# Graph attention network forward pass over a batch of graphs

A Trainium2 kernel in raw Bass, and a series of changes to it. Each change is traced through the code, then its result is given.

The kernel takes two graphs per turn of a hardware loop and runs both through the interleaved list `STEPS`; every engine's stream walks that list in the same order. The tensor engine writes numbered groups into a ring of four PSUM banks, counts each in `s_mm`, and reuses a bank only after Scalar or Vector has read it and counted `s_free` of that bank. `readout`, `product` and `done` turn a step's key and the turn number `it` into a semaphore threshold, so the counts run on across turns. Pool does masks, rstd and bias adds; Scalar does PSUM copies, exponentials and Gelu; Vector does reductions, scaling and normalisation. Vector orders its own dependent instructions with `link` on `s_dve`, and Sync loads each turn's inputs and stores `X[u]` under `s_store[u]`.

## The inputs

The reference program's inputs, by name, type and shape:

~~~text
x: float32 [16, 512, 256]
adj: int32 [16, 512, 512]
L0_gnn_W1: float32 [256, 512]
L0_gnn_att_src1: float32 [4, 128]
L0_gnn_att_dst1: float32 [4, 128]
L0_gnn_b1: float32 [512]
L0_gnn_W2: float32 [512, 256]
L0_gnn_att_src2: float32 [1, 256]
L0_gnn_att_dst2: float32 [1, 256]
L0_gnn_b2: float32 [256]
L1_gnn_attn_w: float32 [3, 512]
L1_gnn_attn_b: float32 [3]
L1_gnn_W1: float32 [3, 256, 1024]
L1_gnn_b1: float32 [3, 1024]
L1_gnn_W2: float32 [3, 1024, 256]
L1_gnn_b2: float32 [3, 256]
L1_gnn_g1: float32 [3, 256]
L1_gnn_beta1: float32 [3, 256]
L1_gnn_g2: float32 [3, 256]
L1_gnn_beta2: float32 [3, 256]
L2_gnn_attn_w_src: float32 [256]
L2_gnn_attn_w_dst: float32 [256]
L2_gnn_attn_b: float32 [1]
L3_gnn_W: float32 [256, 256]
L3_gnn_b: float32 [256]
L3_gnn_attn: float32 [256, 256]
~~~

## The kernel

This version passes the check below.

~~~python
from contextlib import ExitStack
import concourse.bass as bass
from concourse import mybir
ALU = mybir.AluOpType
ACT = mybir.ActivationFunctionType
F32 = mybir.dt.float32
BF16 = mybir.dt.bfloat16
I32 = mybir.dt.int32
P = 128
UNITS = 2
BANKS = 4
BIG = 1e30
SLOPE = 0.2
EPS = 1e-5
HEADS = 4
ATT_L1, ATT_L2 = HEADS + 1, HEADS + 4
def steps_of(u):
    s = [("load", u, 0), ("mask", u, 0), ("norm", u, 0), ("turn", u, 0), ("proj1", u, 0), ("max", u, 0)]
    for h in range(HEADS):
        s.append(("weights", u, h))
        if h + 1 < HEADS:
            s.append(("max", u, h + 1))
        s.append(("gather", u, h))
    s += [("elu", u, 0), ("turn1", u, 0), ("proj2", u, 0)]
    s += [("max", u, HEADS), ("weights", u, HEADS), ("gather", u, HEADS)]
    s.append(("norm", u, 1))
    for l in range(3):
        a = ATT_L1 + l
        s += [("score", u, l), ("max", u, a), ("weights", u, a), ("gather", u, a), ("affine", u, 2 * l),
              ("turn", u, 1 + l), ("ffn", u, l), ("affine", u, 2 * l + 1)]
    s += [("resid", u, 0), ("norm", u, 2), ("score", u, 3)]
    s += [("max", u, ATT_L2), ("weights", u, ATT_L2), ("gather", u, ATT_L2)]
    s += [("norm", u, 3), ("turn", u, 4), ("dotproj", u, 0), ("dotscore", u, 0), ("dotturn", u, 0),
          ("dotout", u, 0), ("store", u, 0)]
    return s
def interleave():
    lists = [steps_of(u) for u in range(UNITS)]
    return [s for group in zip(*lists) for s in group]
STEPS = interleave()
def plan(T, KC, FC):
    groups, marks = [], {}
    def mark(name, *keys):
        marks.setdefault(name, []).extend(keys)
    for name, u, n in STEPS:
        if name == "mask":
            mark("edges", u)
            mark("masks", u)
            groups += [("maskT", u, c) for c in range(T)]
        elif name == "norm":
            mark("moments", (u, "n", n))
            mark("rstd", (u, "n", n))
            mark("normed", (u, n))
            if n == 0:
                mark("xbias", u)
        elif name == "affine":
            mark("moments", (u, "a", n))
            mark("rstd", (u, "a", n))
            mark("layered", (u, n))
        elif name == "turn":
            groups += [("turn", u, n, c) for c in range(KC)]
            if 1 <= n <= 3:
                mark("hbias", (u, n - 1))
        elif name == "proj1":
            groups += [("cols1", u)] + [("values1", u, t) for t in range(T)]
            mark("ones1", u)
        elif name == "proj2":
            groups += [("cols2", u)] + [("values2", u, t) for t in range(T)]
        elif name == "score":
            mark("cols", (u, n))
        elif name == "max":
            groups.append(("arow", u, n))
            mark("shift", (u, n))
        elif name == "weights":
            mark("rows", (u, n, 2), (u, n, 1))
            for t in range(T):
                mark("low", (u, n, t))
                mark("high", (u, n, t))
                mark("masked", (u, n, t))
                mark("exp", (u, n, t))
        elif name == "gather":
            groups += [("gather", u, n, t) for t in range(T)]
        elif name == "elu":
            mark("elu_exp", *[(u, t) for t in range(T)])
            mark("elu", *[(u, t) for t in range(T)])
        elif name == "turn1":
            groups += [("turn1", u, c) for c in range(T)]
        elif name == "ffn":
            groups += [("up", u, n, f) for f in range(FC)] + [("down", u, n, t) for t in range(T)]
        elif name == "resid":
            mark("summed", u)
        elif name == "dotproj":
            groups += [("hT", u, c) for c in range(KC)] + [("h", u, t) for t in range(T)]
            groups += [("haT", u, c) for c in range(KC)]
        elif name == "dotscore":
            groups += [("dots", u, t) for t in range(T)]
            mark("dotmax", u)
            mark("dotexp", u)
        elif name == "dotturn":
            groups += [("probT", u, t) for t in range(T)]
        elif name == "dotout":
            groups += [("dotout", u, t) for t in range(T)]
            mark("out_exp", *[(u, t) for t in range(T)])
            mark("out", u)
    return groups, marks
def gnn_kernel(nc, x, adj, w1, as1, ad1, b1, w2, as2, ad2, b2, aw, ab, fw1, fb1, fw2, fb2, g1, be1, g2, be2,
               sw, dw, sb2, w3t, b3, attn3, b3_by_part, out):
    B, N, D = x.shape
    T = N // P
    KC = D // P
    HF = w1.shape[1] // HEADS
    D1 = HEADS * HF
    LAYERS, _, FF = fw1.shape
    FC = FF // P
    TURNS = B // UNITS
    assert HF == P and D1 == N and T == HEADS and FC == 2 * T
    groups, marks = plan(T, KC, FC)
    group_at = {g: i for i, g in enumerate(groups)}
    mark_at = {name: {k: i for i, k in enumerate(keys)} for name, keys in marks.items()}
    uses_of_bank = [len(range(b, len(groups), BANKS)) for b in range(BANKS)]
    with ExitStack() as ctx:
        def sb(name, shape, dt=F32):
            return ctx.enter_context(nc.sbuf_tensor(name, shape, dt))
        def sem(name):
            return ctx.enter_context(nc.semaphore(name))
        W1 = sb("W1", [P, KC, D1])
        W2 = sb("W2", [P, T, D])
        FW1 = sb("FW1", [P, LAYERS, KC, FF])
        FW2 = sb("FW2", [P, LAYERS, FC, D])
        W3T = sb("W3T", [P, KC, D])
        A3 = sb("A3", [P, KC, D])
        b1row = sb("b1row", [P, D1])
        b2row = sb("b2row", [P, D])
        g_row = sb("g_row", [P, 2 * LAYERS, D])
        be_row = sb("be_row", [P, 2 * LAYERS, D])
        fb2row = sb("fb2row", [P, LAYERS, D])
        s_row = sb("s_row", [P, LAYERS + 1, 2, D])
        s_bias = sb("s_bias", [P, LAYERS + 1])
        b3row = sb("b3row", [P, D])
        fb1col = sb("fb1col", [P, LAYERS, FC])
        b3col = sb("b3col", [P, KC])
        wa1 = sb("wa1", [P, KC, 2 * HEADS])
        wa2 = sb("wa2", [P, T, 2])
        ident = sb("ident", [P, P])
        identb = sb("identb", [P, P], BF16)
        offdiag = sb("offdiag", [P, P], BF16)
        c_eps = sb("c_eps", [P, T])
        c_neg1 = sb("c_neg1", [P, T])
        c_half = sb("c_half", [P, T])
        gate = sb("gate", [P, 64])
        junk = sb("junk", [P, T, N], BF16)
        edges = sb("edges", [P, T, N], I32)
        def per_unit(name, shape, dt=F32):
            return [sb(f"{name}{u}", shape, dt) for u in range(UNITS)]
        X = per_unit("X", [P, T, D])
        HX = per_unit("HX", [P, T, D + 1])
        HT = per_unit("HT", [P, KC, N])
        M3 = per_unit("M3", [P, T, N], BF16)
        MN = per_unit("MN", [P, T, N], BF16)
        MT = per_unit("MT", [P, T, N], BF16)
        LOW = per_unit("LOW", [P, 2, N])
        Z = per_unit("Z", [P, T, N])
        G = per_unit("G", [P, T, N])
        V1 = per_unit("V1", [P, T, HEADS * (HF + 1)])
        ab1 = per_unit("ab1", [P, T, 2 * HEADS])
        ab2 = per_unit("ab2", [P, T, 2])
        cols = per_unit("cols", [P, 2, 5, T])
        a_low = per_unit("a_low", [P, 2, T])
        stats = per_unit("stats", [P, T, 6])
        mv = per_unit("mv", [P, T, 2])
        norm_c = per_unit("norm_c", [P, 4, T])
        rden = per_unit("rden", [P, T])
        dmax = per_unit("dmax", [P, 4, T])
        dden = per_unit("dden", [P, T])
        ring = [ctx.enter_context(nc.psum_tensor(f"ring{b}", [P, N], F32)) for b in range(BANKS)]
        row_hi = [ctx.enter_context(nc.psum_tensor(f"row_hi{u}", [P, N], F32)) for u in range(UNITS)]
        row_lo = [ctx.enter_context(nc.psum_tensor(f"row_lo{u}", [P, N], F32)) for u in range(UNITS)]
        s_w = sem("weights_loaded")
        s_const = sem("constants_set")
        s_fold = sem("score_weights_folded")
        s_x = [sem(f"x_loaded{u}") for u in range(UNITS)]
        s_adj = sem("adj_loaded")
        s_store = [sem(f"stored{u}") for u in range(UNITS)]
        s_mm = sem("product_done")
        s_free = [sem(f"bank_read{b}") for b in range(BANKS)]
        s_dve = sem("vector_step")
        s_pool = sem("pool_step")
        S = {name: sem(f"{name}_done") for name in marks}
        SEED = 1
        def bank(key):
            return ring[group_at[key] % BANKS]
        def freed(key):
            return s_free[group_at[key] % BANKS]
        def product(it, key):
            return it * len(groups) + group_at[key] + 1
        def readout(it, key):
            g = group_at[key]
            return SEED + it * uses_of_bank[g % BANKS] + g // BANKS + 1
        def done(it, name, key):
            return (SEED if name == "edges" else 0) + it * len(marks[name]) + mark_at[name][key] + 1
        def V1h(u, t, h):
            return V1[u][:, t, h * (HF + 1):(h + 1) * (HF + 1)]
        def H1T(u, c):
            return V1[u][:, :, :].rearrange("p t n -> p (t n)")[:, c * N:(c + 1) * N]
        def hidden(u, f):
            return G[u][:, f, :] if f < T else H1T(u, f - T)
        def R1(u, t):
            return G[u][:, :, :].rearrange("p t n -> p (t n)")[:, t * D:(t + 1) * D]
        def a_cols(u, n):
            return ab1[u][:, :, n] if n < HEADS else ab2[u][:, :, 0]
        def b_cols(u, n):
            return ab1[u][:, :, HEADS + n] if n < HEADS else ab2[u][:, :, 1]
        def masks(u, n):
            return (MN[u], MT[u]) if n <= HEADS else (MT[u], MN[u])
        def values(u, n, t):
            return V1h(u, t, n) if n < HEADS else HX[u][:, t, :]
        nodes = "b (t p) d -> b p t d"
        x_v, adj_v, out_v = (a.rearrange(nodes, p=P) for a in (x, adj, out))
        block = ctx.enter_context(nc.Block())
        loads = [
            (W1[:, :, :], w1.rearrange("(k p) n -> p k n", p=P)),
            (W2[:, :, :], w2.rearrange("(k p) n -> p k n", p=P)),
            (W3T[:, :, :], w3t.rearrange("(k p) n -> p k n", p=P)),
            (A3[:, :, :], attn3.rearrange("(k p) n -> p k n", p=P)),
            (b1row[:, :], b1.partition_broadcast(P)),
            (b2row[:, :], b2.partition_broadcast(P)),
            (b3row[:, :], b3.partition_broadcast(P)),
            (fb1col[:, :, :], fb1),
            (b3col[:, :], b3_by_part),
            (fb2row[:, :, :], fb2.partition_broadcast(P)),
            (s_row[:, LAYERS, 0, :], dw.partition_broadcast(P)),
            (s_row[:, LAYERS, 1, :], sw.partition_broadcast(P)),
            (s_bias[:, 0:LAYERS], ab.partition_broadcast(P)),
            (s_bias[:, LAYERS:LAYERS + 1], sb2.partition_broadcast(P)),
            (G[0][:, 0, :], as1.rearrange("h f -> (h f)").partition_broadcast(P)),
            (G[0][:, 1, :], ad1.rearrange("h f -> (h f)").partition_broadcast(P)),
            (G[0][:, 2, 0:D], as2.rearrange("h f -> (h f)").partition_broadcast(P)),
            (G[0][:, 2, D:2 * D], ad2.rearrange("h f -> (h f)").partition_broadcast(P)),
        ]
        for l in range(LAYERS):
            loads += [
                (FW1[:, l, :, :], fw1[l].rearrange("(k p) n -> p k n", p=P)),
                (FW2[:, l, :, :], fw2[l].rearrange("(k p) n -> p k n", p=P)),
                (g_row[:, 2 * l, :], g1[l].partition_broadcast(P)),
                (g_row[:, 2 * l + 1, :], g2[l].partition_broadcast(P)),
                (be_row[:, 2 * l, :], be1[l].partition_broadcast(P)),
                (be_row[:, 2 * l + 1, :], be2[l].partition_broadcast(P)),
                (s_row[:, l, 1, :], aw[l, 0:D].partition_broadcast(P)),
                (s_row[:, l, 0, :], aw[l, D:2 * D].partition_broadcast(P)),
            ]
        @block.sync
        def _(sp):
            for free in s_free:
                sp.sem_inc(free, SEED)
            sp.sem_inc(S["edges"], SEED)
            for u in range(UNITS):
                sp.sem_inc(s_store[u], 16 * SEED)
            for dst, src in loads:
                sp.dma_start(dst, src).then_inc(s_w, 16)
            with sp.Fori(0, TURNS) as it:
                for name, u, n in STEPS:
                    if name == "load":
                        sp.wait_ge(s_store[u], 16 * SEED + it * 16)
                        sp.dma_start(X[u][:, :, :], x_v[it * UNITS + u]).then_inc(s_x[u], 16)
                        sp.wait_ge(S["edges"], SEED + it * UNITS + u)
                        sp.dma_start(edges[:, :, :], adj_v[it * UNITS + u]).then_inc(s_adj, 16)
                    elif name == "store":
                        sp.wait_ge(S["out"], done(it, "out", u))
                        sp.dma_start(out_v[it * UNITS + u], X[u][:, :, :]).then_inc(s_store[u], 16)
            for u in range(UNITS):
                sp.wait_ge(s_store[u], 16 * SEED + 16 * TURNS)
        @block.gpsimd
        def _(pool):
            pool.memset(ident[:, :], 0.0)
            pool.memset(identb[:, :], 0.0)
            pool.memset(offdiag[:, :], 1.0)
            pool.memset(c_eps[:, :], EPS)
            pool.memset(c_neg1[:, :], -1.0)
            for u in range(UNITS):
                pool.memset(HX[u][:, :, D:D + 1], 1.0)
            pool.memset(c_half[:, :], -0.5).then_inc(s_const, 1)
            pool.wait_ge(s_const, 1)
            for m, v in ((ident, 1.0), (identb, 1.0), (offdiag, 0.0)):
                pool.affine_select(out=m[:, :], in_=m[:, :], compare_op=ALU.not_equal, fill=v, base=0,
                                   pattern=[[-1, P]], channel_multiplier=1).then_inc(s_const, 1)
            pool.wait_ge(s_const, 4)
            pool.wait_ge(s_w, 16 * len(loads))
            links = [0]
            with pool.Fori(0, TURNS) as it:
                def link(ins):
                    links[0] += 1
                    ins.then_inc(s_pool, 1)
                    pool.wait_ge(s_pool, it * POOL_LINKS + links[0])
                POOL_LINKS = UNITS * (1 + 2 * (4 + 2 * LAYERS))
                for name, u, n in STEPS:
                    if name == "mask":
                        pool.wait_ge(S["edges"], done(it, "edges", u))
                        for t in range(T):
                            d = MN[u][:, t, t * P:(t + 1) * P]
                            pool.tensor_tensor(d, d, offdiag[:, :], ALU.mult)
                        for t in range(T):
                            pool.wait_ge(freed(("maskT", u, t)), readout(it, ("maskT", u, t)))
                            d = MT[u][:, t, t * P:(t + 1) * P]
                            ins = pool.tensor_tensor(d, d, offdiag[:, :], ALU.mult)
                        ins.then_inc(S["masks"], 1)
                    elif name in ("norm", "affine"):
                        key = (u, name[0], n)
                        pool.wait_ge(S["moments"], done(it, "moments", key))
                        c = norm_c[u]
                        pool.tensor_tensor(c[:, 2, :], mv[u][:, :, 0], c_neg1[:, :], ALU.mult)
                        link(pool.tensor_tensor(c[:, 0, :], mv[u][:, :, 1], c_eps[:, :], ALU.add))
                        link(pool.tensor_tensor(c[:, 1, :], c[:, 0, :], c_half[:, :], ALU.pow))
                        pool.tensor_tensor(c[:, 3, :], c[:, 2, :], c[:, 1, :], ALU.mult).then_inc(S["rstd"], 1)
                        if name == "norm" and n == 0:
                            pool.wait_ge(S["normed"], done(it, "normed", (u, 0)))
                            for t in range(T):
                                ins = pool.tensor_tensor(X[u][:, t, :], X[u][:, t, :], b2row[:, :], ALU.add)
                            ins.then_inc(S["xbias"], 1)
                    elif name == "proj1":
                        ones = V1[u][:, :, :].rearrange("p t (h f) -> p t h f", h=HEADS)[:, :, :, HF]
                        pool.memset(ones, 1.0).then_inc(S["ones1"], 1)
                    elif name == "turn" and 1 <= n <= LAYERS:
                        pool.wait_ge(s_mm, product(it, ("turn", u, n, KC - 1)))
                        for t in range(T):
                            ins = pool.tensor_tensor(HX[u][:, t, 0:D], HX[u][:, t, 0:D], fb2row[:, n - 1, :],
                                                     ALU.add)
                        ins.then_inc(S["hbias"], 1)
                    elif name == "weights":
                        for t in range(T):
                            pool.wait_ge(S["high"], done(it, "high", (u, n, t)))
                            pool.tensor_tensor(Z[u][:, t, :], Z[u][:, t, :], masks(u, n)[0][:, t, :],
                                               ALU.add).then_inc(S["masked"], 1)
                    elif name == "resid":
                        pool.wait_ge(S["layered"], done(it, "layered", (u, 2 * LAYERS - 1)))
                        link(pool.tensor_tensor(X[u][:, 0:T // 2, :], X[u][:, 0:T // 2, :],
                                                HX[u][:, 0:T // 2, 0:D], ALU.add))
                        pool.tensor_tensor(X[u][:, T // 2:T, :], X[u][:, T // 2:T, :],
                                           HX[u][:, T // 2:T, 0:D], ALU.add).then_inc(S["summed"], 1)
                assert links[0] == POOL_LINKS, links[0]
        @block.scalar
        def _(act):
            act.wait_ge(s_w, 16 * len(loads))
            with act.Fori(0, TURNS) as it:
                def read(dst, src_of, key, func=ACT.Copy, **kw):
                    act.wait_ge(s_mm, product(it, key))
                    act.activation(dst, src_of(bank(key)), func, **kw).then_inc(freed(key), 1)
                for name, u, n in STEPS:
                    if name == "mask":
                        for c in range(T):
                            read(MT[u][:, c, :], lambda b: b[:, :].bitcast(BF16)[:, 0:N], ("maskT", u, c))
                    elif name == "norm":
                        act.wait_ge(S["rstd"], done(it, "rstd", (u, "n", n)))
                        for t in range(T):
                            ins = act.activation(HX[u][:, t, 0:D], X[u][:, t, :], ACT.Relu,
                                                 bias=norm_c[u][:, 3, t:t + 1], scale=norm_c[u][:, 1, t:t + 1])
                        ins.then_inc(S["normed"], 1)
                    elif name == "turn":
                        for c in range(KC):
                            read(HT[u][:, c, :], lambda b: b[:, :], ("turn", u, n, c))
                    elif name == "proj1":
                        act.wait_ge(S["ones1"], done(it, "ones1", u))
                        for t in range(T):
                            v = V1[u][:, t, :].rearrange("p (h f) -> p h f", h=HEADS)[:, :, 0:HF]
                            read(v, lambda b: b[:, :].rearrange("p (h f) -> p h f", h=HEADS), ("values1", u, t))
                    elif name == "proj2":
                        for t in range(T):
                            read(HX[u][:, t, 0:D], lambda b: b[:, 0:D], ("values2", u, t))
                    elif name == "weights":
                        def low(t):
                            if t == 0:
                                act.wait_ge(S["rows"], done(it, "rows", (u, n, 2)))
                            if t >= 2:
                                act.wait_ge(S["high"], done(it, "high", (u, n, t - 2)))
                            act.activation(LOW[u][:, t % 2, :], row_lo[u][:, :], ACT.Identity,
                                           bias=a_low[u][:, n % 2, t:t + 1]).then_inc(S["low"], 1)
                        def exp(t):
                            act.wait_ge(S["masked"], done(it, "masked", (u, n, t)))
                            act.activation(Z[u][:, t, :], Z[u][:, t, :], ACT.Exp).then_inc(S["exp"], 1)
                        low(0)
                        low(1)
                        for t in range(2, T):
                            low(t)
                            exp(t - 2)
                        exp(T - 2)
                        exp(T - 1)
                    elif name == "elu":
                        for t in range(T):
                            if t == 0:
                                key = ("gather", u, HEADS - 1, T - 1)
                                act.wait_ge(freed(key), readout(it, key))
                            act.activation(Z[u][:, t, :], G[u][:, t, :], ACT.Exp).then_inc(S["elu_exp"], 1)
                    elif name == "turn1":
                        for c in range(T):
                            read(H1T(u, c), lambda b: b[:, :], ("turn1", u, c))
                    elif name == "ffn":
                        for f in range(FC):
                            read(hidden(u, f), lambda b: b[:, :], ("up", u, n, f), ACT.Gelu,
                                 bias=fb1col[:, n, f:f + 1])
                    elif name == "dotproj":
                        for c in range(KC):
                            read(G[u][:, c, :], lambda b: b[:, :], ("hT", u, c), ACT.Identity,
                                 bias=b3col[:, c:c + 1])
                        for c in range(KC):
                            read(G[u][:, KC + c, :], lambda b: b[:, :], ("haT", u, c))
                    elif name == "dotscore":
                        act.wait_ge(S["dotmax"], done(it, "dotmax", u))
                        for t in range(T):
                            ins = act.activation(Z[u][:, t, :], Z[u][:, t, :], ACT.Exp,
                                                 bias=dmax[u][:, 3, t:t + 1], accum_out=dden[u][:, t:t + 1])
                        ins.then_inc(S["dotexp"], 1)
                    elif name == "dotturn":
                        for t in range(T):
                            read(G[u][:, t, :], lambda b: b[:, :], ("probT", u, t))
                    elif name == "dotout":
                        for t in range(T):
                            key = ("dotout", u, t)
                            act.wait_ge(freed(key), readout(it, key))
                            act.activation(Z[u][:, t, D:2 * D], Z[u][:, t, 0:D],
                                           ACT.Exp).then_inc(S["out_exp"], 1)
        @block.tensor
        def _(pe):
            pe.wait_ge(s_const, 4)
            pe.wait_ge(s_w, 16 * len(loads))
            pe.wait_ge(s_fold, 1)
            with pe.Fori(0, TURNS) as it:
                seen = [-1] * BANKS
                def begin(key):
                    b, use = group_at[key] % BANKS, group_at[key] // BANKS
                    if use > seen[b]:
                        seen[b] = use
                        pe.wait_ge(freed(key), readout(it, key) - 1)
                    return bank(key)
                def after(key):
                    b, use = group_at[key] % BANKS, group_at[key] // BANKS
                    if use + 1 > seen[b]:
                        seen[b] = use + 1
                        pe.wait_ge(freed(key), readout(it, key))
                def spread(dst, col):
                    for t in range(T):
                        ins = pe.matmul(dst[:, t * P:(t + 1) * P], col[:, t:t + 1].broadcast_to([P, P]),
                                        ident[:, :], start=True, stop=True)
                    return ins
                def transpose4(key, src):
                    b = begin(key)
                    for t in range(T):
                        ins = pe.transpose(b[:, t * P:(t + 1) * P], src(t), ident[:, :])
                    ins.then_inc(s_mm, 1)
                def product_of(key, width, lhs, rhs, chunks):
                    b = begin(key)
                    for k in range(chunks):
                        ins = pe.matmul(b[:, 0:width], lhs(k), rhs(k), start=(k == 0), stop=(k == chunks - 1))
                    ins.then_inc(s_mm, 1)
                for name, u, n in STEPS:
                    if name == "mask":
                        pe.wait_ge(S["edges"], done(it, "edges", u))
                        for c in range(T):
                            b = begin(("maskT", u, c))[:, :].bitcast(BF16)
                            for t in range(T):
                                ins = pe.transpose(b[:, t * P:(t + 1) * P], M3[u][:, t, c * P:(c + 1) * P],
                                                   identb[:, :])
                            ins.then_inc(s_mm, 1)
                    elif name == "turn":
                        if n in (0, 4):
                            pe.wait_ge(S["normed"], done(it, "normed", (u, 0 if n == 0 else 3)))
                        else:
                            pe.wait_ge(S["layered"], done(it, "layered", (u, 2 * (n - 1))))
                        for c in range(KC):
                            transpose4(("turn", u, n, c), lambda t: HX[u][:, t, c * P:(c + 1) * P])
                    elif name == "proj1":
                        for c in range(KC):
                            after(("turn", u, 0, c))
                        b = begin(("cols1", u))
                        for t in range(T):
                            for k in range(KC):
                                ins = pe.matmul(b[:, t * 2 * HEADS:(t + 1) * 2 * HEADS],
                                                HT[u][:, k, t * P:(t + 1) * P], wa1[:, k, :],
                                                start=(k == 0), stop=(k == KC - 1))
                        ins.then_inc(s_mm, 1)
                        for t in range(T):
                            product_of(("values1", u, t), D1, lambda k: HT[u][:, k, t * P:(t + 1) * P],
                                       lambda k: W1[:, k, :], KC)
                    elif name == "proj2":
                        for c in range(T):
                            after(("turn1", u, c))
                        b = begin(("cols2", u))
                        for t in range(T):
                            for k in range(T):
                                ins = pe.matmul(b[:, t * 2:(t + 1) * 2], H1T(u, k)[:, t * P:(t + 1) * P],
                                                wa2[:, k, :], start=(k == 0), stop=(k == T - 1))
                        ins.then_inc(s_mm, 1)
                        for t in range(T):
                            product_of(("values2", u, t), D, lambda k: H1T(u, k)[:, t * P:(t + 1) * P],
                                       lambda k: W2[:, k, :], T)
                    elif name == "max":
                        if n < HEADS:
                            after(("cols1", u))
                        elif n == HEADS:
                            after(("cols2", u))
                        else:
                            pe.wait_ge(S["cols"], done(it, "cols", (u, n - ATT_L1)))
                        spread(begin(("arow", u, n)), a_cols(u, n)).then_inc(s_mm, 1)
                    elif name == "weights":
                        pe.wait_ge(S["shift"], done(it, "shift", (u, n)))
                        spread(row_lo[u], cols[u][:, n % 2, 4, :]).then_inc(S["rows"], 1)
                        spread(row_hi[u], cols[u][:, n % 2, 3, :]).then_inc(S["rows"], 1)
                    elif name == "gather":
                        pe.wait_ge(S["exp"], done(it, "exp", (u, n, T - 1)))
                        if n < HEADS:
                            for t in range(T):
                                after(("values1", u, t))
                        if n == HEADS:
                            for t in range(T):
                                after(("values2", u, t))
                        width = (HF if n < HEADS else D) + 1
                        for t in range(T):
                            product_of(("gather", u, n, t), width, lambda s: Z[u][:, s, t * P:(t + 1) * P],
                                       lambda s: values(u, n, s), T)
                    elif name == "turn1":
                        pe.wait_ge(S["elu"], done(it, "elu", (u, T - 1)))
                        for c in range(T):
                            transpose4(("turn1", u, c), lambda t: G[u][:, t, c * P:(c + 1) * P])
                    elif name == "ffn":
                        for c in range(KC):
                            after(("turn", u, n + 1, c))
                        for f in range(FC):
                            product_of(("up", u, n, f), N, lambda k: FW1[:, n, k, f * P:(f + 1) * P],
                                       lambda k: HT[u][:, k, :], KC)
                        for f in reversed(range(FC)):
                            after(("up", u, n, f))
                        for t in range(T):
                            product_of(("down", u, n, t), D, lambda k: hidden(u, k)[:, t * P:(t + 1) * P],
                                       lambda k: FW2[:, n, k, :], FC)
                    elif name == "dotproj":
                        for c in range(KC):
                            after(("turn", u, 4, c))
                        for c in range(KC):
                            product_of(("hT", u, c), N, lambda k: W3T[:, k, c * P:(c + 1) * P],
                                       lambda k: HT[u][:, k, :], KC)
                        for t in range(T):
                            product_of(("h", u, t), D, lambda k: HT[u][:, k, t * P:(t + 1) * P],
                                       lambda k: W3T[:, k, :], KC)
                        for c in range(KC):
                            after(("hT", u, c))
                        for c in range(KC):
                            product_of(("haT", u, c), N, lambda k: A3[:, k, c * P:(c + 1) * P],
                                       lambda k: G[u][:, k, :], KC)
                    elif name == "dotscore":
                        for c in range(KC):
                            after(("haT", u, c))
                        for t in range(T):
                            product_of(("dots", u, t), N, lambda k: G[u][:, KC + k, t * P:(t + 1) * P],
                                       lambda k: G[u][:, k, :], KC)
                    elif name == "dotturn":
                        pe.wait_ge(S["dotexp"], done(it, "dotexp", u))
                        for c in range(T):
                            transpose4(("probT", u, c), lambda t: Z[u][:, t, c * P:(c + 1) * P])
                    elif name == "dotout":
                        for t in range(T):
                            after(("probT", u, t))
                            after(("h", u, t))
                        for t in range(T):
                            product_of(("dotout", u, t), D, lambda k: G[u][:, k, t * P:(t + 1) * P],
                                       lambda k: HX[u][:, k, 0:D], T)
        @block.vector
        def _(dve):
            dve.wait_ge(s_w, 16 * len(loads))
            for k in range(KC):
                for c in range(2 * HEADS):
                    h = c % HEADS
                    dve.tensor_tensor_reduce(junk[:, 0, 0:HF], W1[:, k, h * HF:(h + 1) * HF],
                                             G[0][:, c // HEADS, h * HF:(h + 1) * HF], 1.0, 0.0, ALU.mult,
                                             ALU.add, wa1[:, k, c:c + 1]).then_inc(s_dve, 1)
                    dve.wait_ge(s_dve, k * 2 * HEADS + c + 1)
            PRE = KC * 2 * HEADS + 2 * T
            for k in range(T):
                for c in range(2):
                    dve.tensor_tensor_reduce(junk[:, 0, 0:D], W2[:, k, :], G[0][:, 2, c * D:(c + 1) * D], 1.0, 0.0,
                                             ALU.mult, ALU.add, wa2[:, k, c:c + 1]).then_inc(s_dve, 1)
                    dve.wait_ge(s_dve, KC * 2 * HEADS + k * 2 + c + 1)
            dve.memset(gate[:, :], 0.0).then_inc(s_fold, 1)
            dve.wait_ge(s_fold, 1)
            links = [0]
            with dve.Fori(0, TURNS) as it:
                LINKS = UNITS * DVE_LINKS
                def link(ins):
                    links[0] += 1
                    ins.then_inc(s_dve, 1)
                    dve.wait_ge(s_dve, it * LINKS + PRE + links[0])
                def take(ins):
                    links[0] += 1
                    ins.then_inc(s_dve, 1)
                    return it * LINKS + PRE + links[0]
                gates = [0]
                def pass_gate():
                    g = gates[0] % gate.shape[1]
                    gates[0] += 1
                    dve.memset(gate[:, g:g + 1], 0.0)
                def moments(src, key):
                    for t in range(T):
                        ins = dve.bn_stats(stats[u][:, t, :], src(t))
                    link(ins)
                    pass_gate()
                    for t in range(T):
                        ins = dve.bn_aggr(mv[u][:, t, :], stats[u][:, t, :])
                    ins.then_inc(S["moments"], 1)
                for name, u, n in STEPS:
                    if name == "mask":
                        dve.wait_ge(s_adj, it * 16 * UNITS + 16 * (u + 1))
                        link(dve.tensor_scalar(M3[u][:, :, :], edges[:, :, :], 0.0, -BIG, ALU.is_le, ALU.mult))
                        dve.tensor_copy(MN[u][:, :, :], M3[u][:, :, :]).then_inc(S["edges"], 1)
                    elif name == "norm":
                        if n == 0:
                            dve.wait_ge(s_x[u], it * 16 + 16)
                        elif n == 2:
                            dve.wait_ge(S["summed"], done(it, "summed", u))
                        else:
                            key = ("gather", u, HEADS if n == 1 else ATT_L2, T - 1)
                            dve.wait_ge(freed(key), readout(it, key))
                        moments(lambda t: X[u][:, t, :], (u, "n", n))
                    elif name == "affine":
                        l = n // 2
                        key = ("gather", u, ATT_L1 + l, T - 1) if n % 2 == 0 else ("down", u, l, T - 1)
                        dve.wait_ge(freed(key), readout(it, key))
                        src = (lambda t: R1(u, t)) if n % 2 == 0 else (lambda t: Z[u][:, t, 0:D])
                        moments(src, (u, "a", n))
                        dve.wait_ge(S["rstd"], done(it, "rstd", (u, "a", n)))
                        for t in range(T):
                            at = dve.scalar_tensor_tensor(out=src(t), in0=src(t), scalar=mv[u][:, t, 0:1],
                                                          in1=g_row[:, n, :], op0=ALU.subtract, op1=ALU.mult)
                            if t == T - 1:
                                link(at)
                        for t in range(T):
                            ins = dve.scalar_tensor_tensor(out=HX[u][:, t, 0:D], in0=src(t),
                                                           scalar=norm_c[u][:, 1, t:t + 1],
                                                           in1=be_row[:, n, :], op0=ALU.mult, op1=ALU.add)
                        ins.then_inc(S["layered"], 1)
                    elif name in ("proj1", "proj2"):
                        key, dst = (("cols1", u), ab1[u]) if name == "proj1" else (("cols2", u), ab2[u])
                        w = dst.shape[2]
                        dve.wait_ge(s_mm, product(it, key))
                        dve.tensor_copy(dst[:, :, :], bank(key)[:, 0:T * w].rearrange("p (t c) -> p t c", c=w)
                                        ).then_inc(freed(key), 1)
                    elif name == "score":
                        if n < LAYERS and n > 0:
                            dve.wait_ge(S["layered"], done(it, "layered", (u, 2 * n - 1)))
                        else:
                            dve.wait_ge(S["normed"], done(it, "normed", (u, 1 if n == 0 else 2)))
                        pass_gate()
                        for t in range(T):
                            for c in range(2):
                                ins = dve.tensor_tensor_reduce(junk[:, t, c * D:(c + 1) * D], HX[u][:, t, 0:D],
                                                               s_row[:, n, c, :], 1.0, 0.0, ALU.mult, ALU.add,
                                                               ab2[u][:, t, c:c + 1])
                        link(ins)
                        dve.tensor_scalar(ab2[u][:, :, 1], ab2[u][:, :, 1], s_bias[:, n:n + 1], None,
                                          ALU.add).then_inc(S["cols"], 1)
                    elif name == "max":
                        key = ("arow", u, n)
                        c = cols[u][:, n % 2]
                        if n in (0, ATT_L1, ATT_L2, HEADS):
                            dve.wait_ge(S["masks"], done(it, "masks", u))
                        dve.wait_ge(s_mm, product(it, key))
                        for t in range(T):
                            if t == 0:
                                pass_gate()
                            ins = dve.tensor_tensor_reduce(junk[:, t, :], bank(key)[:, :], masks(u, n)[1][:, t, :], 1.0,
                                                           -3e38, ALU.add, ALU.max, c[:, 0, t:t + 1])
                        ins.then_inc(freed(key), 1)
                        dve.wait_ge(freed(key), readout(it, key))
                        a, b = a_cols(u, n), b_cols(u, n)
                        link(dve.tensor_tensor(c[:, 1, :], c[:, 0, :], b, ALU.add))
                        link(dve.scalar_tensor_tensor(out=c[:, 2, :], in0=c[:, 1, :], scalar=SLOPE, in1=c[:, 1, :],
                                                      op0=ALU.mult, op1=ALU.max))
                        dve.tensor_tensor(c[:, 3, :], b, c[:, 2, :], ALU.subtract)
                        dve.tensor_scalar(a_low[u][:, n % 2, :], a, SLOPE, None, ALU.mult)
                        dve.scalar_tensor_tensor(out=c[:, 4, :], in0=b, scalar=SLOPE, in1=c[:, 2, :],
                                                 op0=ALU.mult, op1=ALU.subtract).then_inc(S["shift"], 1)
                    elif name == "weights":
                        dve.wait_ge(S["rows"], done(it, "rows", (u, n, 1)))
                        for t in range(T):
                            dve.wait_ge(S["low"], done(it, "low", (u, n, t)))
                            dve.scalar_tensor_tensor(out=Z[u][:, t, :], in0=row_hi[u][:, :],
                                                     scalar=a_cols(u, n)[:, t:t + 1], in1=LOW[u][:, t % 2, :],
                                                     op0=ALU.add, op1=ALU.max).then_inc(S["high"], 1)
                    elif name == "gather":
                        width = HF if n < HEADS else D
                        if n == HEADS:
                            dve.wait_ge(S["xbias"], done(it, "xbias", u))
                        at = [None] * T
                        def scale(t):
                            key = ("gather", u, n, t)
                            if n < HEADS:
                                dst, add = G[u][:, t, n * HF:(n + 1) * HF], b1row[:, n * HF:(n + 1) * HF]
                            elif n in (HEADS, ATT_L2):
                                dst = add = X[u][:, t, :]
                            else:
                                dst, add = R1(u, t), HX[u][:, t, 0:D]
                            dve.wait_ge(s_dve, at[t])
                            dve.scalar_tensor_tensor(out=dst, in0=bank(key)[:, 0:width], scalar=rden[u][:, t:t + 1],
                                                     in1=add, op0=ALU.mult, op1=ALU.add).then_inc(freed(key), 1)
                        for t in range(T):
                            key = ("gather", u, n, t)
                            dve.wait_ge(s_mm, product(it, key))
                            at[t] = take(dve.reciprocal(rden[u][:, t:t + 1], bank(key)[:, width:width + 1]))
                            if t:
                                scale(t - 1)
                        scale(T - 1)
                    elif name == "elu":
                        for t in range(T):
                            dve.wait_ge(S["elu_exp"], done(it, "elu_exp", (u, t)))
                            link(dve.tensor_scalar(Z[u][:, t, :], Z[u][:, t, :], 1.0, -1.0, ALU.min, ALU.add))
                            dve.scalar_tensor_tensor(out=G[u][:, t, :], in0=G[u][:, t, :], scalar=0.0,
                                                     in1=Z[u][:, t, :], op0=ALU.max, op1=ALU.add
                                                     ).then_inc(S["elu"], 1)
                    elif name == "ffn":
                        dve.wait_ge(S["hbias"], done(it, "hbias", (u, n)))
                        for t in range(T):
                            key = ("down", u, n, t)
                            dve.wait_ge(s_mm, product(it, key))
                            dve.tensor_tensor(Z[u][:, t, 0:D], bank(key)[:, 0:D], HX[u][:, t, 0:D],
                                              ALU.add).then_inc(freed(key), 1)
                    elif name == "dotproj":
                        for t in range(T):
                            key = ("h", u, t)
                            dve.wait_ge(s_mm, product(it, key))
                            dve.tensor_tensor(HX[u][:, t, 0:D], bank(key)[:, 0:D], b3row[:, :],
                                              ALU.add).then_inc(freed(key), 1)
                    elif name == "dotscore":
                        c = dmax[u]
                        for t in range(T):
                            key = ("dots", u, t)
                            dve.wait_ge(s_mm, product(it, key))
                            pass_gate()
                            dve.tensor_tensor_reduce(Z[u][:, t, :], bank(key)[:, :], M3[u][:, t, :], 1.0, -3e38,
                                                     ALU.add, ALU.max, c[:, 0, t:t + 1]).then_inc(freed(key), 1)
                            dve.wait_ge(freed(key), readout(it, key))
                        link(dve.tensor_scalar(c[:, 1, :], c[:, 0, :], 1e9, 0.0, ALU.mult, ALU.min))
                        link(dve.tensor_tensor(c[:, 2, :], c[:, 1, :], c[:, 1, :], ALU.subtract))
                        dve.scalar_tensor_tensor(out=c[:, 3, :], in0=c[:, 0, :], scalar=-1.0, in1=c[:, 2, :],
                                                 op0=ALU.mult, op1=ALU.add).then_inc(S["dotmax"], 1)
                    elif name == "dotturn":
                        dve.wait_ge(S["dotexp"], done(it, "dotexp", u))
                        link(dve.reciprocal(rden[u][:, :], dden[u][:, :]))
                    elif name == "dotout":
                        for t in range(T):
                            key = ("dotout", u, t)
                            dve.wait_ge(s_mm, product(it, key))
                            dve.tensor_scalar(Z[u][:, t, 0:D], bank(key)[:, 0:D], rden[u][:, t:t + 1], None,
                                              ALU.mult).then_inc(freed(key), 1)
                        for t in range(T):
                            dve.wait_ge(S["out_exp"], done(it, "out_exp", (u, t)))
                            e, y = Z[u][:, t, D:2 * D], Z[u][:, t, 0:D]
                            link(dve.tensor_scalar(e, e, 1.0, -1.0, ALU.min, ALU.add))
                            link(dve.scalar_tensor_tensor(out=y, in0=y, scalar=0.0, in1=e, op0=ALU.max,
                                                          op1=ALU.add))
                            ins = dve.tensor_tensor(X[u][:, t, :], X[u][:, t, :], y, ALU.add)
                        ins.then_inc(S["out"], 1)
                assert links[0] == LINKS, links[0]
DVE_LINKS = 1 + (4 + 6) + 6 + 4 + 9 * 2 + 9 * 4 + 4 + 2 + 1 + 4 * 2
_INS = ["x", "adj", "L0_gnn_W1", "L0_gnn_att_src1", "L0_gnn_att_dst1", "L0_gnn_b1", "L0_gnn_W2",
        "L0_gnn_att_src2", "L0_gnn_att_dst2", "L0_gnn_b2", "L1_gnn_attn_w", "L1_gnn_attn_b", "L1_gnn_W1",
        "L1_gnn_b1", "L1_gnn_W2", "L1_gnn_b2", "L1_gnn_g1", "L1_gnn_beta1", "L1_gnn_g2", "L1_gnn_beta2",
        "L2_gnn_attn_w_src", "L2_gnn_attn_w_dst", "L2_gnn_attn_b", "L3_gnn_W", "L3_gnn_b", "L3_gnn_attn"]
def kernel(**inputs):
    import numpy as np
    import concourse.bacc as bacc
    from concourse.bass_utils import run_bass_kernel_spmd as run
    nc = bacc.Bacc("TRN2", target_bir_lowering=False, num_devices=1)
    arrays, args = {}, []
    for name in _INS + ["b3_by_part"]:
        a = np.asarray(inputs["L3_gnn_b" if name == "b3_by_part" else name])
        if name == "L1_gnn_b1":
            a = a.reshape(a.shape[0], -1, P).transpose(2, 0, 1)
        if name == "b3_by_part":
            a = a.reshape(-1, P).T
        if name == "L3_gnn_W":
            a = a.T
        a = np.ascontiguousarray(a)
        arrays[f"in_{name}"] = a
        args.append(nc.dram_tensor(f"in_{name}", a.shape, mybir.dt.from_np(a.dtype), kind="ExternalInput").ap())
    out = nc.dram_tensor("out", inputs["x"].shape, F32, kind="ExternalOutput").ap()
    gnn_kernel(nc, *args, out)
    r = run(nc, [arrays], core_ids=[0])
    return r.results[0]["out"]
~~~

## The check

Each version is built for the chip and then run in the instruction-level simulator with its race detector on. The run must end, and the outputs must be finite and agree with the reference within bounds. A version can fail by a data race (a PSUM bank conflict among them), a semaphore race, a deadlock, NaN or inf, wrong values, a read of memory that it has not written, or a refusal by the build. The simulator fills memory that was never written with NaN and refuses most reads of bytes that still belong to an earlier tile.

## Change 1, to the kernel above

~~~diff
--- before.py
+++ after.py
@@ -194,9 +194,9 @@
             return it * len(groups) + group_at[key] + 1
         def readout(it, key):
             g = group_at[key]
-            return SEED + it * uses_of_bank[g % BANKS] + g // BANKS + 1
+            return it * uses_of_bank[g % BANKS] + g // BANKS + 1
         def done(it, name, key):
-            return (SEED if name == "edges" else 0) + it * len(marks[name]) + mark_at[name][key] + 1
+            return it * len(marks[name]) + mark_at[name][key] + 1
         def V1h(u, t, h):
             return V1[u][:, t, h * (HF + 1):(h + 1) * (HF + 1)]
         def H1T(u, c):
@@ -249,25 +249,20 @@
             ]
         @block.sync
         def _(sp):
-            for free in s_free:
-                sp.sem_inc(free, SEED)
-            sp.sem_inc(S["edges"], SEED)
-            for u in range(UNITS):
-                sp.sem_inc(s_store[u], 16 * SEED)
             for dst, src in loads:
                 sp.dma_start(dst, src).then_inc(s_w, 16)
             with sp.Fori(0, TURNS) as it:
                 for name, u, n in STEPS:
                     if name == "load":
-                        sp.wait_ge(s_store[u], 16 * SEED + it * 16)
+                        sp.wait_ge(s_store[u], it * 16)
                         sp.dma_start(X[u][:, :, :], x_v[it * UNITS + u]).then_inc(s_x[u], 16)
-                        sp.wait_ge(S["edges"], SEED + it * UNITS + u)
+                        sp.wait_ge(S["edges"], it * UNITS + u)
                         sp.dma_start(edges[:, :, :], adj_v[it * UNITS + u]).then_inc(s_adj, 16)
                     elif name == "store":
                         sp.wait_ge(S["out"], done(it, "out", u))
                         sp.dma_start(out_v[it * UNITS + u], X[u][:, :, :]).then_inc(s_store[u], 16)
             for u in range(UNITS):
-                sp.wait_ge(s_store[u], 16 * SEED + 16 * TURNS)
+                sp.wait_ge(s_store[u], 16 * TURNS)
         @block.gpsimd
         def _(pool):
             pool.memset(ident[:, :], 0.0)
~~~

The change removes the initial increments of `s_free`, `S["edges"]` and `s_store` in the sync stream and lowers every threshold built from `SEED` by the same amount. Two things are to be checked: whether every wait on `s_free`, `S["edges"]` and `s_store` counts from zero, and whether the first-turn waits in `begin` and in the `load` step pass with nothing yet counted.

In the kernel above each `s_free[b]` starts at 1, `S["edges"]` at 1 and each `s_store[u]` at 16. The diff removes these increments and takes 1, 1 and 16 out of the thresholds. Every wait on `s_free`, in whichever stream, gets its number from `readout`, and each group adds one increment to its bank. `S["edges"]` gains one per unit and turn from the `tensor_copy` into `MN[u]`, and is awaited through `done` or `it * UNITS + u`. `s_store[u]` gains 16 per turn, and the closing wait asks for `16 * TURNS`, all of them. Each wait names the same event with a count from zero.

In turn 0, groups 0 to 3 have `g // BANKS` = 0, so `begin` asks for 0 and passes on four unused banks; group 4 asks for 1, the readout of group 0. `load` asks `s_store[u]` for 0. For `edges`, unit 0 asks for 0. Unit 1 asks for 1, which comes with unit 0's `tensor_copy`, behind the linked `tensor_scalar` that reads `edges`, and that needs only DMAs already issued.

Verdict: it passes the check.

Result: the version passed the check.

## Change 2, on top of change 1

~~~diff
--- before.py
+++ after.py
@@ -185,7 +185,6 @@
         s_dve = sem("vector_step")
         s_pool = sem("pool_step")
         S = {name: sem(f"{name}_done") for name in marks}
-        SEED = 1
         def bank(key):
             return ring[group_at[key] % BANKS]
         def freed(key):
@@ -417,18 +416,11 @@
             pe.wait_ge(s_w, 16 * len(loads))
             pe.wait_ge(s_fold, 1)
             with pe.Fori(0, TURNS) as it:
-                seen = [-1] * BANKS
                 def begin(key):
-                    b, use = group_at[key] % BANKS, group_at[key] // BANKS
-                    if use > seen[b]:
-                        seen[b] = use
-                        pe.wait_ge(freed(key), readout(it, key) - 1)
+                    pe.wait_ge(freed(key), readout(it, key) - 1)
                     return bank(key)
                 def after(key):
-                    b, use = group_at[key] % BANKS, group_at[key] // BANKS
-                    if use + 1 > seen[b]:
-                        seen[b] = use + 1
-                        pe.wait_ge(freed(key), readout(it, key))
+                    pe.wait_ge(freed(key), readout(it, key))
                 def spread(dst, col):
                     for t in range(T):
                         ins = pe.matmul(dst[:, t * P:(t + 1) * P], col[:, t:t + 1].broadcast_to([P, P]),
@@ -519,7 +511,7 @@
                         for f in range(FC):
                             product_of(("up", u, n, f), N, lambda k: FW1[:, n, k, f * P:(f + 1) * P],
                                        lambda k: HT[u][:, k, :], KC)
-                        for f in reversed(range(FC)):
+                        for f in range(FC):
                             after(("up", u, n, f))
                         for t in range(T):
                             product_of(("down", u, n, t), D, lambda k: hidden(u, k)[:, t * P:(t + 1) * P],
~~~

The change deletes the `SEED` definition, makes `begin` and `after` wait at every call, and awaits the `up` readouts in rising order. Two things are to be checked: whether every `s_free` threshold in `begin` and `after` is reachable without later tensor work, and whether the waits before the `down` products cover the readouts of all `FC` pieces of `hidden`.

`begin` for group g asks for the readout of group g - 4, the previous one on its bank; for the first four groups of a turn it asks for `it * uses_of_bank[g % BANKS]`, the readouts of earlier turns. `after` asks for the readout of a group already issued. In the version it starts from, `seen[b]` held the highest count awaited on the bank this turn, and only calls at or below it were skipped. Nothing lowers `s_free`, so those calls now pass at once and no threshold is new. `SEED` has no reader left: `readout`, `done` and the sync stream have lost the term.

`FC` is 8 over 4 banks, so pieces f and f + 4 share a bank. `begin` for f + 4 has already asked for the readout of f, so `after` for f = 0 to 3 passes, and for f = 4 to 7 it waits one count higher. The increment rides on Scalar's Gelu activation into `hidden(u, f)`, which waits for its own `up` product. All eight pieces, four in `G[u]` and four in `V1[u]`, are written before the first `down` matmul.

Verdict: it passes the check.

Result: the version passed the check.

## Change 3, on top of change 1

~~~diff
--- before.py
+++ after.py
@@ -146,8 +146,8 @@
         c_eps = sb("c_eps", [P, T])
         c_neg1 = sb("c_neg1", [P, T])
         c_half = sb("c_half", [P, T])
-        gate = sb("gate", [P, 64])
-        junk = sb("junk", [P, T, N], BF16)
+        gate = sb("gate", [P, 1])
+        junk = sb("junk", [P, N], BF16)
         edges = sb("edges", [P, T, N], I32)
         def per_unit(name, shape, dt=F32):
             return [sb(f"{name}{u}", shape, dt) for u in range(UNITS)]
@@ -185,7 +185,6 @@
         s_dve = sem("vector_step")
         s_pool = sem("pool_step")
         S = {name: sem(f"{name}_done") for name in marks}
-        SEED = 1
         def bank(key):
             return ring[group_at[key] % BANKS]
         def freed(key):
@@ -561,14 +560,14 @@
             for k in range(KC):
                 for c in range(2 * HEADS):
                     h = c % HEADS
-                    dve.tensor_tensor_reduce(junk[:, 0, 0:HF], W1[:, k, h * HF:(h + 1) * HF],
+                    dve.tensor_tensor_reduce(junk[:, 0:HF], W1[:, k, h * HF:(h + 1) * HF],
                                              G[0][:, c // HEADS, h * HF:(h + 1) * HF], 1.0, 0.0, ALU.mult,
                                              ALU.add, wa1[:, k, c:c + 1]).then_inc(s_dve, 1)
                     dve.wait_ge(s_dve, k * 2 * HEADS + c + 1)
             PRE = KC * 2 * HEADS + 2 * T
             for k in range(T):
                 for c in range(2):
-                    dve.tensor_tensor_reduce(junk[:, 0, 0:D], W2[:, k, :], G[0][:, 2, c * D:(c + 1) * D], 1.0, 0.0,
+                    dve.tensor_tensor_reduce(junk[:, 0:D], W2[:, k, :], G[0][:, 2, c * D:(c + 1) * D], 1.0, 0.0,
                                              ALU.mult, ALU.add, wa2[:, k, c:c + 1]).then_inc(s_dve, 1)
                     dve.wait_ge(s_dve, KC * 2 * HEADS + k * 2 + c + 1)
             dve.memset(gate[:, :], 0.0).then_inc(s_fold, 1)
@@ -584,11 +583,8 @@
                     links[0] += 1
                     ins.then_inc(s_dve, 1)
                     return it * LINKS + PRE + links[0]
-                gates = [0]
                 def pass_gate():
-                    g = gates[0] % gate.shape[1]
-                    gates[0] += 1
-                    dve.memset(gate[:, g:g + 1], 0.0)
+                    dve.memset(gate[:, :], 0.0)
                 def moments(src, key):
                     for t in range(T):
                         ins = dve.bn_stats(stats[u][:, t, :], src(t))
@@ -642,10 +638,9 @@
                         pass_gate()
                         for t in range(T):
                             for c in range(2):
-                                ins = dve.tensor_tensor_reduce(junk[:, t, c * D:(c + 1) * D], HX[u][:, t, 0:D],
-                                                               s_row[:, n, c, :], 1.0, 0.0, ALU.mult, ALU.add,
-                                                               ab2[u][:, t, c:c + 1])
-                        link(ins)
+                                link(dve.tensor_tensor_reduce(junk[:, 0:D], HX[u][:, t, 0:D], s_row[:, n, c, :], 1.0,
+                                                              0.0, ALU.mult, ALU.add, ab2[u][:, t, c:c + 1]))
+                                pass_gate()
                         dve.tensor_scalar(ab2[u][:, :, 1], ab2[u][:, :, 1], s_bias[:, n:n + 1], None,
                                           ALU.add).then_inc(S["cols"], 1)
                     elif name == "max":
@@ -655,10 +650,11 @@
                             dve.wait_ge(S["masks"], done(it, "masks", u))
                         dve.wait_ge(s_mm, product(it, key))
                         for t in range(T):
-                            if t == 0:
-                                pass_gate()
-                            ins = dve.tensor_tensor_reduce(junk[:, t, :], bank(key)[:, :], masks(u, n)[1][:, t, :], 1.0,
+                            pass_gate()
+                            ins = dve.tensor_tensor_reduce(junk[:, :], bank(key)[:, :], masks(u, n)[1][:, t, :], 1.0,
                                                            -3e38, ALU.add, ALU.max, c[:, 0, t:t + 1])
+                            if t < T - 1:
+                                link(ins)
                         ins.then_inc(freed(key), 1)
                         dve.wait_ge(freed(key), readout(it, key))
                         a, b = a_cols(u, n), b_cols(u, n)
@@ -750,7 +746,7 @@
                             ins = dve.tensor_tensor(X[u][:, t, :], X[u][:, t, :], y, ALU.add)
                         ins.then_inc(S["out"], 1)
                 assert links[0] == LINKS, links[0]
-DVE_LINKS = 1 + (4 + 6) + 6 + 4 + 9 * 2 + 9 * 4 + 4 + 2 + 1 + 4 * 2
+DVE_LINKS = 1 + (4 + 6) + 6 + 4 * 8 + 9 * (3 + 2) + 9 * 4 + 4 + 2 + 1 + 4 * 2
 _INS = ["x", "adj", "L0_gnn_W1", "L0_gnn_att_src1", "L0_gnn_att_dst1", "L0_gnn_b1", "L0_gnn_W2",
         "L0_gnn_att_src2", "L0_gnn_att_dst2", "L0_gnn_b2", "L1_gnn_attn_w", "L1_gnn_attn_b", "L1_gnn_W1",
         "L1_gnn_b1", "L1_gnn_W2", "L1_gnn_b2", "L1_gnn_g1", "L1_gnn_beta1", "L1_gnn_g2", "L1_gnn_beta2",
~~~

The change shrinks `gate` to one column and `junk` to one row block, adds links between the reductions that share them, raises `DVE_LINKS`, and deletes `SEED`. Two things are to be checked: whether successive writes of `gate` and of `junk` are ordered by a wait, and whether `DVE_LINKS` equals the `link` and `take` calls per unit, so that `s_dve` thresholds stay exact.

In `score` every reduction into `junk` goes through `link`; `max` links t = 0 to 2 and awaits `freed(key)` after t = 3. Each next write of `junk` stands behind such a wait. `gate` is now one column, written by every `pass_gate()`. In `moments` that memset follows `link(ins)`, the wait for the last `bn_stats`, and only four `bn_aggr` come after it. `STEPS` runs `norm` 1 of unit 0, `norm` 1 of unit 1, then `score` 0 of unit 0. This `score` waits for `done(it, "normed", (0, 1))`, which leads back through Scalar and Pool to unit 0's `bn_aggr`, and calls `pass_gate()`. Unit 1's memset lies after everything Vector has awaited, so two writes of `gate` are unordered.

The trailing `pass_gate()` of unit 0's `score` and the first one of unit 1's form another such pair, later in the stream. `DVE_LINKS` is 1 + 10 + 6 + 32 + 45 + 36 + 4 + 2 + 1 + 8 = 145, the calls per unit, and `SEED` has no reader. Both memsets write 0.0 and nothing reads `gate`, so only the detector's rule is broken; a chip's output would not change.

Verdict: it fails with a data race.

Result: the version failed with a data race.

~~~text
RaceCondition: Single-core race (core 0)
WRITE(gate) without proper synchronization with prior op WRITE(gate) which is DVE instruction #395, but this WRITE is only synchronized with DVE instructions through #394.
Prior Instruction I-4815 : DVE Memset wait:S[vector_step]>=R[DVE_tmp_4812] out=[dt.float32@gate_set:[[1, 128], [1, 1]]] mode=Const constant=0 
Current Instruction I-4821 : DVE Memset wait:S[normed_done]>=R[DVE_tmp_4562] out=[dt.float32@gate_set:[[1, 128], [1, 1]]] mode=Const constant=0 
~~~

## Change 4, to the kernel above

~~~diff
--- before.py
+++ after.py
@@ -267,7 +267,7 @@
                         sp.wait_ge(S["out"], done(it, "out", u))
                         sp.dma_start(out_v[it * UNITS + u], X[u][:, :, :]).then_inc(s_store[u], 16)
             for u in range(UNITS):
-                sp.wait_ge(s_store[u], 16 * SEED + 16 * TURNS)
+                sp.wait_ge(s_store[u], 16 * TURNS)
         @block.gpsimd
         def _(pool):
             pool.memset(ident[:, :], 0.0)
~~~

The change lowers the sync stream's closing wait on each `s_store[u]` by `16 * SEED` and keeps the initial increments. Two things are to be checked: whether the closing wait passes only once the last store from `X[u]` has landed in `out`, and whether no store is still in flight when the block ends and `X[u]` and `s_store[u]` are given back.

`sp.sem_inc(s_store[u], 16 * SEED)` puts 16 in each counter before the loop, and each turn's store adds 16. After the store of turn k the count is 16 + 16 * (k + 1), so the last one, k = `TURNS` - 1, brings 16 + 16 * `TURNS`. The closing wait now asks for `16 * TURNS`, the count after the last store but one. The last turn's `load` already asked for exactly this, `16 * SEED + it * 16` with `it` = `TURNS` - 1. The closing wait therefore passes at once for both units and says nothing about the last store.

Sync issues that store after `S["out"]` and moves on. The DMA page of the Trainium skill says that only a transfer's full 16 increments show its data has landed. `s_store[u]` is awaited in two places, `load` and the closing loop, and no `load` follows. The block ends, and `X[u]` and `s_store[u]` are given back, with no engine ordered after the final 16 increments of either counter. On a chip too, no wait in the program holds its end until the last two graphs are in `out`.

Verdict: it fails with a semaphore race.

Result: the version failed with a semaphore race.

~~~text
SemaphoreRace: The program ends on core 0 but no engine of the core is ordered after these semaphore increments. Wait for each on core 0 before the program ends (a plain Pool drain also waits for Pool's own DMAs):
  semaphore $106 stored0: SP (I-141) (incremented it to 144)
  semaphore $107 stored1: SP (I-143) (incremented it to 144)
~~~
